# A change to a kernel

A Trainium2 kernel in Tile. Each change is traced through the code before it is run; then its result is given, and at the end why.

## The reference

~~~python
import numpy as np
import jax
import jax.numpy as jnp
def _softmax(x, axis=-1):
    return jax.nn.softmax(x, axis=axis)
def _gelu(x):
    return jax.nn.gelu(x, approximate=True)
def _silu(x):
    return jax.nn.silu(x)
def _sigmoid(x):
    return jax.nn.sigmoid(x)
def _layernorm(x, axis=-1, eps=1e-05):
    m = jnp.mean(x, axis=axis, keepdims=True)
    v = jnp.var(x, axis=axis, keepdims=True)
    return (x - m) / jnp.sqrt(v + eps)
def _scatter_add(tgt, idx, src, axis=0):
    return tgt.at[idx].add(src)
def _segment_sum(src, seg, n):
    return jax.ops.segment_sum(src, seg, n)
kernel_name = 'mk_seq_preln_d1_jaxref_r8_dd3721'
def setup_inputs(seed: int=0):
    np.random.seed(seed)
    _w = jnp.asarray
    def _L0_attn_setup():
        import jax, jax.numpy as jnp
        import numpy as np
        B, L, D_IN, D_OUT, H, WIN = (1, 256, 128, 128, 16, 64)
        D_H = D_OUT // H
        key = jax.random.key(seed)
        ks = jax.random.split(key, 5)
        s = 0.02
        return {'x': jax.random.normal(ks[0], (B, L, D_IN), dtype=jnp.float32), 'Wq': jax.random.normal(ks[1], (D_IN, D_OUT), dtype=jnp.float32) * s, 'Wk': jax.random.normal(ks[2], (D_IN, D_OUT), dtype=jnp.float32) * s, 'Wv': jax.random.normal(ks[3], (D_IN, D_OUT), dtype=jnp.float32) * s, 'Wo': jax.random.normal(ks[4], (D_OUT, D_IN), dtype=jnp.float32) * s}
    _L0_attn_in = _L0_attn_setup()
    def _L0_ffn_setup():
        import jax, jax.numpy as jnp
        import numpy as np
        TOP_K = 2
        CAPACITY_FACTOR = 1.0
        key = jax.random.key(seed)
        ks = jax.random.split(key, 4)
        sl, bs, hs, ffn, E = (256, 8, 128, 512, 8)
        x = jax.random.normal(ks[0], (sl, bs, hs), dtype=jnp.float32)
        w_router = jax.random.normal(ks[1], (hs, E), dtype=jnp.float32) * 0.02
        w1 = jax.random.normal(ks[2], (E, hs, ffn), dtype=jnp.float32) * 0.02
        w2 = jax.random.normal(ks[3], (E, ffn, hs), dtype=jnp.float32) * 0.02
        bias = jnp.zeros((1, 1, hs), dtype=jnp.float32)
        return {'x': x, 'w_router': w_router, 'w1': w1, 'w2': w2, 'bias': bias}
    _L0_ffn_in = _L0_ffn_setup()
    _d = {'L0_attn_x': _L0_attn_in['x'], 'L0_attn_Wq': _L0_attn_in['Wq'], 'L0_attn_Wk': _L0_attn_in['Wk'], 'L0_attn_Wv': _L0_attn_in['Wv'], 'L0_attn_Wo': _L0_attn_in['Wo'], 'L0_ffn_w_router': _L0_ffn_in['w_router'], 'L0_ffn_w1': _L0_ffn_in['w1'], 'L0_ffn_w2': _L0_ffn_in['w2'], 'L0_ffn_bias': _L0_ffn_in['bias']}
    _x0 = _d['L0_attn_x']
    _d['L0_attn_x'] = jax.random.normal(jax.random.fold_in(jax.random.key(seed), 1), (8, 1024, 128), dtype=_x0.dtype)
    del _x0
    return _d
def reference(L0_attn_x, L0_attn_Wq, L0_attn_Wk, L0_attn_Wv, L0_attn_Wo, L0_ffn_w_router, L0_ffn_w1, L0_ffn_w2, L0_ffn_bias):
    def _L0_attn_ref(x, Wq, Wk, Wv, Wo):
        import jax, jax.numpy as jnp
        import numpy as np
        B, L, D_IN, D_OUT, H, WIN = (1, 256, 128, 128, 16, 64)
        D_H = D_OUT // H
        Bx, Lx, _ = x.shape
        W = min(WIN, Lx)
        scale = D_H ** (-0.5)
        def split_heads(t):
            return t.reshape(Bx, Lx, H, D_H).transpose(0, 2, 1, 3)
        q = split_heads(x @ Wq)
        k = split_heads(x @ Wk)
        v = split_heads(x @ Wv)
        offsets = jnp.arange(W) - (W - 1)
        idx = jnp.arange(Lx)[:, None] + offsets[None, :]
        invalid = idx < 0
        idx = jnp.clip(idx, 0, Lx - 1)
        k_win = jnp.take(k, idx, axis=2)
        v_win = jnp.take(v, idx, axis=2)
        scores = jnp.einsum('bhld,bhlwd->bhlw', q, k_win) * scale
        scores = jnp.where(invalid[None, None, :, :], -jnp.inf, scores)
        attn = jax.nn.softmax(scores, axis=-1)
        ctx = jnp.einsum('bhlw,bhlwd->bhld', attn, v_win)
        ctx = ctx.transpose(0, 2, 1, 3).reshape(Bx, Lx, D_OUT)
        return ctx @ Wo
    def _L0_ffn_ref(x, w_router, w1, w2, bias):
        import jax, jax.numpy as jnp
        import numpy as np
        TOP_K = 2
        CAPACITY_FACTOR = 1.0
        sl, bs, hs = x.shape
        E = w_router.shape[1]
        xf = x.reshape(-1, hs)
        T = xf.shape[0]
        capacity = int(CAPACITY_FACTOR * TOP_K * T / E)
        scores = jax.nn.softmax(xf @ w_router, axis=-1)
        expert_weights, top_experts = jax.lax.top_k(scores, TOP_K)
        flat_e = top_experts.reshape(-1)
        flat_w = expert_weights.reshape(-1)
        N = flat_e.shape[0]
        order = jnp.argsort(flat_e, stable=True)
        bin_ids = flat_e[order]
        tpe = jnp.zeros((E,), jnp.int32).at[flat_e].add(1)
        starts = jnp.cumsum(tpe) - tpe
        offsets = jnp.arange(N) - starts[bin_ids]
        valid = offsets < capacity
        slot = jnp.where(valid, bin_ids * capacity + offsets, E * capacity)
        src = order // TOP_K
        xb = jnp.zeros((E * capacity + 1, hs), x.dtype).at[slot].set(xf[src])
        xb = xb[:-1].reshape(E, capacity, hs)
        h = jax.nn.gelu(jnp.einsum('ech,ehf->ecf', xb, w1))
        y = jnp.einsum('ecf,efh->ech', h, w2).reshape(E * capacity, hs)
        yv = jnp.where(valid[:, None], y[jnp.minimum(slot, E * capacity - 1)], 0.0)
        out = jnp.zeros((T, hs), x.dtype).at[src].add(flat_w[order][:, None] * yv)
        return out.reshape(sl, bs, hs) + bias
    x = L0_attn_x
    x = x + _L0_attn_ref(_layernorm(x, axis=-1), L0_attn_Wq, L0_attn_Wk, L0_attn_Wv, L0_attn_Wo)
    x = x + _L0_ffn_ref(_layernorm(x, axis=-1), L0_ffn_w_router, L0_ffn_w1, L0_ffn_w2, L0_ffn_bias)
    return x
_drawn_inputs = setup_inputs
def setup_inputs(seed=0):
    import zlib
    import numpy as np
    out = dict(_drawn_inputs(seed))
    spreads = {'L0_ffn_bias': (0.0, 0.1)}
    factors = {'L0_attn_Wq': 8.0,
     'L0_attn_Wk': 8.0,
     'L0_attn_Wv': 8.0,
     'L0_attn_Wo': 7.971,
     'L0_ffn_w_router': 5.303,
     'L0_ffn_w1': 4.756,
     'L0_ffn_w2': 4.689}
    for name, (base, spread) in spreads.items():
        noise = np.random.default_rng([zlib.crc32(name.encode()), seed]).standard_normal(out[name].shape)
        drawn = base * np.exp(spread * noise) if base else spread * noise
        out[name] = jnp.asarray(drawn.astype(out[name].dtype))
    for name, factor in factors.items():
        out[name] = (out[name] * factor).astype(out[name].dtype)
    return out
~~~

## The kernel

This version passes the check below. Parts that the changes do not touch are left out, as marked.

~~~python
from collections import defaultdict, deque
from contextlib import ExitStack
import concourse.bass as bass
import concourse.tile as tile
from concourse import mybir
from concourse.masks import make_identity
from concourse._compat import with_exitstack
F32 = mybir.dt.float32
BF16 = mybir.dt.bfloat16
I32 = mybir.dt.int32
AF = mybir.ActivationFunctionType
ALU = mybir.AluOpType
AX = mybir.AxisListType
PSUM = bass.MemoryType.PSUM
DRAM = bass.MemoryType.DRAM
P = 128
D = 128
H = 16
DH = D // H
WIN = 64
E = 8
TOP_K = 2
FFN = 512
W = D + 4
EPS = 1e-5
NEG = -1.0e30
NQ = 4
# ... lines 28 to 31 left out
def bc(ap, n):
    return ap.unsqueeze(2).to_broadcast([ap.shape[0], ap.shape[1], n])
def bc_mid(ap, n):
    return ap.unsqueeze(1).to_broadcast([ap.shape[0], n, ap.shape[1]])
@with_exitstack
def kernel_body(
# ... lines 38 to 48 left out
    out: bass.AP,
):
    nc = tc.nc
    B, L, _ = x.shape
    NJ = L // P
    NT = B * NJ
    T = B * L
    CAP = TOP_K * T // E
    NSLOT = E * CAP
    NS = CAP // P
    NW = 2 * NJ
    LP = L + WIN
    HALF = L // 2
    KB = WIN + 32
    SCALE = DH ** -0.5
    const = ctx.enter_context(tc.tile_pool(name="const", bufs=1))
    big = ctx.enter_context(tc.tile_pool(name="big", bufs=1))
    wpool = ctx.enter_context(tc.tile_pool(name="wpool", bufs=2))
    dram = ctx.enter_context(tc.tile_pool(name="dram", bufs=1, space=DRAM))
    xb = dram.tile([NSLOT, W], F32, tag="xb", name="xb")
    acc = dram.tile([T + CAP, D], F32, tag="acc", name="acc")
    def apart(put, group):
        tc.declare_no_dep(put.ins, group=group, reason="no two of them write one row")
        tc.add_to_no_dep_group(group, put.ins)
    def after(ins, of):
        tc.add_manual_dep(
            ins, of.name,
            mybir.DependencyInfo(mybir.DependencyClass.Sync, mybir.DependencyReason.DATA),
            reason="a transfer in step with the tiles",
        )
    def load_w(e):
        w1_sb = wpool.tile([P, FFN], F32, tag="w1", name=f"w1_{e}")
        w2_sb = wpool.tile([P, FFN // P, D], F32, tag="w2", name=f"w2_{e}")
        nc.sync.dma_start(out=w1_sb, in_=w1[e])
        nc.sync.dma_start(out=w2_sb, in_=w2[e].rearrange("(c p) d -> p c d", p=P))
# ... lines 84 to 89 stand in the diff
        a1 = ph.enter_context(tc.tile_pool(name="a1", bufs=1))
        a2 = ph.enter_context(tc.tile_pool(name="a2", bufs=2))
        a3 = ph.enter_context(tc.tile_pool(name="a3", bufs=3))
        ps_u = ph.enter_context(tc.tile_pool(name="ps_u", bufs=3, space=PSUM))
# ... lines 94 to 106 stand in the diff
        wo_sb = c1.tile([P, D + E], F32, tag="wo", name="wo_sb")
        wr_sb = c1.tile([P, E], F32, tag="wr", name="wr_sb")
        bias_sb = c1.tile([P, D], F32, tag="bias", name="bias_sb")
        for t_sb, t_in in (
            (wq_in, wq), (wk_in, wk), (wv_sb[:, 0:D], wv), (wo_sb[:, 0:D], wo),
            (wr_sb, w_router),
        ):
            nc.scalar.dma_start(out=t_sb, in_=t_in)
# ... lines 115 to 120 stand in the diff
        mt_32 = m32[:, KB : KB + 2 * P].rearrange("p (a k) -> p a k", a=2)
        mtf_32 = m32[:, KB + 2 * P : KB + 4 * P].rearrange("p (a k) -> p a k", a=2)
        pad_32 = m32[:, KB + 4 * P :]
        nc.gpsimd.memset(m32, 0.0)
        def select(t, cmp, base, pattern, mult):
            nc.gpsimd.affine_select(
                out=t, in_=t, compare_op=cmp, fill=NEG, base=base,
                pattern=pattern, channel_multiplier=mult,
# ... lines 129 to 135 left out
        select(pad_32, ALU.is_ge, -WIN, [[1, KB]], 32)
        i32s = c1.tile([P, 32], F32, tag="i32s", name="i32s")
        nc.vector.tensor_reduce(
            out=i32s, in_=ident.rearrange("p (g q) -> p q g", g=4), axis=AX.X, op=ALU.add
        )
        i32 = c1.tile([P, 8, 32], BF16, tag="i32", name="i32")
# ... lines 142 to 152 stand in the diff
        nc.vector.tensor_copy(padq, bc(i32s[:, 0:4], 32))
        ms = c1.tile([P, 4, KB], BF16, tag="ms", name="ms")
        mt = c1.tile([P, 2, 2, P], BF16, tag="mt", name="mt")
        padk = c1.tile([P, 4, KB], BF16, tag="padk", name="padk")
        def masks():
# ... lines 158 to 164 left out
            nc.vector.tensor_copy(ms, bc_mid(mall[:, 0:KB], 4))
# ... lines 166 to 168 left out
            nc.vector.tensor_copy(padk, bc_mid(mall[:, KB + 4 * P : 2 * KB + 4 * P], 4))
        wq_sb = c1.tile([P, D], F32, tag="wq", name="wq_sb")
        wk_sb = c1.tile([P, D], F32, tag="wk", name="wk_sb")
        def permute():
            for t_sb, t_in in ((wq_sb, wq_in), (wk_sb, wk_in)):
                nc.scalar.copy(
                    t_sb.rearrange("p (g d r) -> p g d r", g=NQ, r=4),
                    t_in.rearrange("p (g r d) -> p g d r", g=NQ, r=4),
                )
        lt = c1.tile([P, P], F32, tag="lt", name="lt")
        ones = c1.tile([P, P], F32, tag="ones", name="ones")
        nc.gpsimd.memset(ones, 1.0)
# ... lines 181 to 191 stand in the diff
                out=lt, in_=lt, compare_op=ALU.is_gt, fill=-1.0, base=0,
                pattern=[[1, P]], channel_multiplier=-1,
            )
            for e in range(E):
                nc.gpsimd.memset(rev[:, e : e + 1], float(E - e))
                nc.gpsimd.memset(taken[0][:, e : e + 1], float(e * CAP))
                nc.gpsimd.memset(limit[:, e : e + 1], float((e + 1) * CAP))
            for n, t in go_on.items():
                nc.gpsimd.memset(t, 1.0)
                nc.gpsimd.memset(t[:, 0::n], 0.0)
# ... lines 202 to 212 stand in the diff
            nc.tensor.transpose(pw[:, 1, :], wo_sb[:, 0:D], ident)
            wc = wv_sb[:, D:]
            nc.vector.tensor_scalar(wc, pw[:, 0, 0:E], -1.0 / D, None, ALU.mult)
            nc.vector.tensor_tensor(wc, wc, wr_sb, ALU.add)
            woT = a1.tile([P, D], F32, tag="ln_sq", name="woT")
            nc.vector.tensor_copy(woT, pw[:, 1, :])
# ... lines 219 to 245 stand in the diff
        nc.gpsimd.memset(qbd_b[1], 0.0)
        for i in range(2):
            nc.gpsimd.memset(mx_b[i], 0.0)
        class Norm:
            def __init__(self, n, name):
                self.n, self.name = n, name
                self.nm, self.v, self.r, self.nmr = (
                    a2.tile([P, n], F32, tag=f"ln_{k}{n}", name=f"{k}_{name}")
# ... lines 254 to 257 left out
            def root(self, on):
                v, y = self.v, self.r
                h, t = (
                    a2.tile([P, self.n], F32, tag=f"ln_{k}{self.n}", name=f"{k}_{self.name}")
                    for k in ("h", "t")
                )
                nc.vector.tensor_scalar(v, v, 1.0 / D, EPS, ALU.mult, ALU.add)
                yi = y.bitcast(I32)
                nc.vector.tensor_scalar(yi, v.bitcast(I32), 1, None, ALU.logical_shift_right)
                nc.vector.tensor_scalar(yi, yi, -1, 0x5F3759DF, ALU.mult, ALU.add)
                on.tensor_scalar(h, v, -0.5, None, ALU.mult)
                for _ in range(3):
                    on.tensor_tensor(t, y, y, ALU.mult)
                    on.tensor_tensor(t, t, h, ALU.mult)
                    if on is nc.vector:
                        on.scalar_tensor_tensor(y, t, 1.5, y, op0=ALU.add, op1=ALU.mult)
                    else:
                        on.tensor_scalar(t, t, 1.5, None, ALU.add)
                        on.tensor_tensor(y, t, y, ALU.mult)
            def rooted(self):
                nc.vector.tensor_tensor(self.nmr, self.nm, self.r, ALU.mult)
        class Cols:
# ... lines 280 to 294 left out
            def apply(self, rows, out, tiles):
                for j in tiles:
                    nc.scalar.activation(
                        out[:, j], rows[:, j], AF.Identity, bias=self.nmr[:, j : j + 1],
                        scale=self.r[:, j : j + 1],
# ... lines 300 to 303 left out
        xns, qts, ctxs, stds, logits_x = {}, {}, {}, {}, {}
# ... lines 305 to 307 left out
        def turn(b, i):
            pt = ps_t.tile([P, 4, P], F32, tag="pt", name=f"tp_x{b}_{i}")
            for k in range(4):
                nc.tensor.transpose(pt[:, k, :], xns[b][:, 4 * i + k, :], ident)
            nc.vector.tensor_copy(
                xnt_b[b % 2][:, WIN + i * HALF : WIN + (i + 1) * HALF],
                pt.rearrange("p k t -> p (k t)"),
            )
        def queries(b, i):
            if i == 0:
                qts[b] = a2.tile([P, L], F32, tag="qt", name=f"qt_{b}")
            pq = ps_t.tile([P, 512], F32, tag="pt", name=f"pq_{b}_{i}")
# ... lines 320 to 323 left out
            nc.vector.tensor_scalar(
                qts[b][:, i * HALF : (i + 1) * HALF], pq, SCALE, None, ALU.mult
            )
        def keys(b, i):
            pcols = slice(WIN + i * HALF, WIN + (i + 1) * HALF)
            pk = ps_t.tile([P, 512], F32, tag="pt", name=f"pk_{b}_{i}")
            nc.tensor.matmul(pk, lhsT=wk_sb, rhs=xnt_b[b % 2][:, pcols], start=True, stop=True)
            nc.vector.tensor_copy(kt_b[b % 2][:, pcols], pk)
        def values(b, i):
            t0, m = 3 * i, min(3, NJ - 3 * i)
            pv = ps_t.tile([P, 3, D + E], F32, tag="pt", name=f"pv_{b}_{i}")[:, 0:m]
            for k in range(m):
                w0 = WIN + (t0 + k) * P
                nc.tensor.matmul(
                    pv[:, k, :], lhsT=xnt_b[b % 2][:, w0 : w0 + P], rhs=wv_sb,
                    start=True, stop=True,
                )
            if i == 0:
                logits_x[b] = a3.tile([P, NJ, E], F32, tag="lgx", name=f"lgx_{b}")
            nc.vector.tensor_tensor(
                logits_x[b][:, t0 : t0 + m], pv[:, :, D:], bc(stds[b][:, t0 : t0 + m], E),
                ALU.mult,
            )
            for k in range(m):
                own = vbd[:, 2 * (t0 + k) + 1]
# ... lines 349 to 357 stand in the diff
            nc.sync.dma_start(out=wins[64:P, 2 * t0 : 2 * (t0 + m) - 1 : 2], in_=wins[0:64, own])
            up = m if t0 + m < NJ else m - 1
            nc.sync.dma_start(
                out=wins[0:64, 2 * t0 + 2 : 2 * (t0 + up) + 1 : 2],
                in_=wins[64:P, 2 * t0 + 1 : 2 * (t0 + up) : 2],
            )
        def spread(b, i):
            qt, kt, qbd, kbd = qts[b], kt_b[b % 2], qbd_b[i], kbd_b[i]
            for r in range(4):
                nc.sync.dma_start(
                    out=qbd[r::4, r, :], in_=qt[r::4, i * HALF : (i + 1) * HALF]
                )
                nc.sync.dma_start(
                    out=kbd[r::4, r, :], in_=kt[r::4, i * HALF : (i + 1) * HALF + WIN]
# ... lines 372 to 379 stand in the diff
            units = [
                ps_u.tile([P, 2, 512], F32, tag="u", name=f"s_{b}_{j}_{u}") for u in range(2)
            ]
            def place(g, qs):
                return units[g // 2][qs, g % 2, 0 : 4 * KB].rearrange("p (r k) -> p r k", r=4)
            for g in range(NQ):
                nc.tensor.matmul(
                    place(g, slice(0, P)),
                    lhsT=i32[quad(g), 0:4, :].rearrange("p n q -> p (n q)"), rhs=ms[quad(g)],
                    start=True, stop=False, skip_group_check=True, tile_position=(32 * g, 0),
                )
            if j == 0:
                for g in range(NQ):
                    nc.tensor.matmul(
                        place(g, slice(0, P)),
                        lhsT=padq[quad(g)].rearrange("p n q -> p (n q)"), rhs=padk[quad(g)],
                        start=False, stop=False, skip_group_check=True,
                        tile_position=(32 * g, 0),
                    )
            for blk in range(4):
                for g in range(NQ):
                    q0 = j * P + 32 * blk
                    nc.tensor.matmul(
                        place(g, slice(32 * blk, 32 * (blk + 1))),
                        lhsT=qt[quad(g), q0 : q0 + 32],
                        rhs=kbd[quad(g), :, c0 + 32 * blk : c0 + 32 * blk + KB],
                        start=False, stop=True, skip_group_check=True,
                        tile_position=(32 * g, 32 * blk),
# ... lines 408 to 428 stand in the diff
            pr = a2.tile([P, NQ, 2, 4, 64], F32, tag="pr", name=f"pr_{b}_{j}")
            units = [
                ps_u.tile([P, 2, 2, 4, 64], F32, tag="u", name=f"t_{b}_{j}_{u}")
                for u in range(2)
            ]
            for hq in range(2):
                for g in range(NQ):
                    to = units[g // 2][:, g % 2, :, :, 32 * hq : 32 * (hq + 1)]
                    if j:
                        nc.tensor.matmul(
                            to, lhsT=mt[quad(g), 0, hq, :],
                            rhs=i32[quad(g)].rearrange("p (w r) q -> p w r q", w=2),
                            start=hq == 0, stop=False, skip_group_check=True,
                            tile_position=(32 * g, 0),
                        )
                        continue
                    for w in range(2):
                        nc.tensor.matmul(
                            to[:, w], lhsT=mt[quad(g), 1 - w, hq, :], rhs=i32[quad(g), 0:4],
                            start=hq == 0 and w == 0, stop=False, skip_group_check=True,
                            tile_position=(32 * g, 0),
                        )
            for w in range(2):
                q0 = j * P + 64 * w
                c0 = q0 % HALF
                for g in range(NQ):
                    nc.tensor.matmul(
                        units[g // 2][:, g % 2, w], lhsT=kt[quad(g), q0 : q0 + P],
                        rhs=qbd[quad(g), :, c0 : c0 + 64],
                        start=False, stop=False, skip_group_check=True,
# ... lines 459 to 495 stand in the diff
            def __init__(self, b, j0, j1, norm, alone=False):
                self.b, self.j0, self.n, self.alone = b, j0, j1 - j0, alone
                self.name = f"{b}_{j0}"
                self.rows = xrow[b][:, j0:j1]
                self.norm = norm
                self.lg = self.small("lg", E)
            def small(self, tag, *shape, dtype=F32):
                name = f"{tag}_{self.name}"
                if self.alone:
                    return a1.tile(
                        [P, self.n, *shape], dtype, tag=f"{tag}_{self.j0}", name=name
                    )
                if (tag, self.b) not in whole:
                    whole[tag, self.b] = (a3 if tag == "xn2" else a2).tile(
                        [P, NJ, *shape], dtype, tag=tag, name=name
                    )
                return whole[tag, self.b][:, self.j0 : self.j0 + self.n]
            def out(self, i, m):
                po = ps_t.tile([P, 3, D + E], F32, tag="pt", name=f"po_{self.name}_{i}")[:, 0:m]
                for k in range(m):
                    t0 = (self.j0 + i + k) * P
                    nc.tensor.matmul(
                        po[:, k, :], lhsT=ctxs[self.b][:, t0 : t0 + P], rhs=wo_sb,
                        start=True, stop=True,
                    )
                rows = self.rows[:, i : i + m]
                nc.vector.tensor_tensor(rows, po[:, :, 0:D], rows, ALU.add)
                nc.vector.tensor_tensor(
                    self.lg[:, i : i + m], po[:, :, D:],
                    logits_x[self.b][:, self.j0 + i : self.j0 + i + m], ALU.add,
                )
            def mean(self):
                self.norm.mean(self.rows)
            def squares(self, tiles):
                self.norm.squares(self.rows, tiles)
            def apply(self, tiles):
                if tiles[0] == 0:
# ... lines 533 to 544 stand in the diff
                nc.vector.tensor_tensor(self.pe, self.lg, bc(self.norm.r, E), ALU.mult)
                nc.vector.tensor_reduce(out=self.lmx, in_=self.pe, axis=AX.X, op=ALU.max)
                nc.vector.tensor_tensor(self.pe, self.pe, bc(self.lmx, E), ALU.subtract)
                nc.scalar.activation(self.pe, self.pe, AF.Exp)
            def choose(self, k):
                n, pe, xe2 = self.n, self.pe, self.xe2
                if k == 0:
                    t0 = self.b * NJ + self.j0
                    nc.gpsimd.tensor_copy(xe2[:, :, D + 3], tok[:, t0 : t0 + n])
                    nc.vector.tensor_reduce(out=self.lsum, in_=pe, axis=AX.X, op=ALU.add)
                    nc.vector.reciprocal(self.lsum, self.lsum)
                    nc.vector.tensor_tensor(pe, pe, bc(self.lsum, E), ALU.mult)
                    self.hot = [self.small("oh0", E), self.small("oh1", E)]
                top = xe2[:, :, D + k]
                nc.vector.tensor_reduce(out=top, in_=pe, axis=AX.X, op=ALU.max)
                rk = self.small(f"rk{k}", E)
                nc.vector.tensor_tensor(rk, pe, bc(top, E), ALU.is_equal)
                nc.vector.tensor_tensor(rk, rk, bc_mid(rev, n), ALU.mult)
                r1 = xe2[:, :, D + 2] if k == 0 else self.small("r1")
                nc.vector.tensor_reduce(out=r1, in_=rk, axis=AX.X, op=ALU.max)
                oh = self.hot[k]
                nc.vector.tensor_tensor(oh, rk, bc(r1, E), ALU.is_equal)
                if k == 0:
                    nc.vector.scalar_tensor_tensor(
                        pe, oh, -2.0, pe, op0=ALU.mult, op1=ALU.add
                    )
                else:
                    self.both = self.small("both", E)
                    nc.vector.tensor_tensor(self.both, self.hot[0], self.hot[1], ALU.add)
            def count(self):
                self.pc = ps_t.tile([P, 2, NJ * E], F32, tag="pt", name=f"pc_{self.name}")
                both = self.both.rearrange("p j e -> p e j")
                for i, by in enumerate((lt, ones)):
                    nc.tensor.matmul(
                        self.pc[:, i, 0 : self.n * E].rearrange("p (e j) -> p e j", e=E),
                        lhsT=by, rhs=both, start=True, stop=True,
                    )
            def place(self):
                n = self.n
                later, total = (self.pc[:, i, 0 : n * E] for i in range(2))
                now, then = (taken[(Piece.counted + i) % 2] for i in range(2))
                Piece.counted += 1
                upto = a2.tile([P, E * n], F32, tag=f"upto{n}", name=f"upto_{self.name}")
                nc.vector.tensor_tensor_scan(upto, go_on[n], total, 0.0, ALU.mult, ALU.add)
                pos = self.small("pos", E)
                later, upto = (t.rearrange("p (e j) -> p e j", e=E) for t in (later, upto))
                nc.vector.tensor_tensor(pos.rearrange("p j e -> p e j"), later, upto, ALU.add)
                nc.vector.tensor_tensor(then, now, upto[:, :, n - 1], ALU.add)
                nc.vector.tensor_tensor(pos, pos, bc_mid(now, n), ALU.add)
                over = self.small("over", E)
                nc.vector.tensor_tensor(over, pos, bc_mid(limit, n), ALU.is_ge)
                nc.vector.scalar_tensor_tensor(
                    pos, over, float(4 * NSLOT), pos, op0=ALU.mult, op1=ALU.add
                )
                self.pos = pos
            def slots(self):
                slots = []
                for k in range(TOP_K):
                    nc.vector.tensor_tensor(self.hot[k], self.hot[k], self.pos, ALU.mult)
                    sl = self.small(f"sl{k}")
                    nc.vector.tensor_reduce(out=sl, in_=self.hot[k], axis=AX.X, op=ALU.add)
                    si = self.small(f"si{k}", dtype=I32)
                    nc.vector.tensor_copy(si, sl)
                    slots.append(si)
# ... lines 609 to 615 stand in the diff
                ins = nc.gpsimd.indirect_dma_start(
                    out=xb[:, :],
                    out_offset=bass.IndirectOffsetOnAxis(ap=slot, axis=0),
                    in_=row,
                    in_offset=None,
                    bounds_check=NSLOT - 1,
                    oob_is_err=False,
                )
                apart(ins, "xb")
                if behind is not None:
                    after(ins.ins, behind.ins)
        plan = defaultdict(list)
        def at(b, j, call, *args):
            plan[b * NJ + j].append((call, args))
        firsts, seconds = {}, {}
        def first_norm(b, name):
            start_row(b)
            firsts[b] = Norm(NJ, name).cols(0, NJ)
        def pair_norm(b):
            start_row(b + 3)
            both = Norm(2 * NJ, f"p{b}")
            firsts[b + 3] = both.cols(NJ, NJ)
            seconds[b] = [both.cols(0, NJ)]
        def begin(b, j0, j1, alone=False):
            norm = seconds[b].pop() if j1 - j0 == NJ else Norm(j1 - j0, f"f{b}_{j0}").cols(
                0, j1 - j0
            )
            seconds[b, j0] = Piece(b, j0, j1, norm, alone)
        def of(b, j0, what, *args):
            getattr(seconds[b, j0], what)(*args)
        def mean_first(b):
            firsts[b].mean(xrow[b])
        def squares_first(b, tiles):
            firsts[b].squares(xrow[b], tiles)
# ... lines 650 to 725 left out
        def half(b, j0, *steps):
# ... lines 727 to 792 left out
        for i in range(2):
            n0 = Norm(4, f"a0_{i}").cols(0, 4)
            halves.append((n0, xrow[0][:, 4 * i : 4 * i + 4], xns[0][:, 4 * i : 4 * i + 4]))
        def half_norm(i, stage):
            n0, rows, out_ = halves[i]
            if stage == 0:
                n0.mean(rows)
                n0.squares(rows, FOUR[0])
            else:
                n0.norm.root(nc.vector)
                n0.norm.rooted()
                n0.apply(rows, out_, FOUR[0])
# ... lines 805 to 817 left out
        for half_vbd in (vbd[:, 0:NJ], vbd[:, NJ:]):
            after(nc.gpsimd.memset(half_vbd, 0.0).ins, normed.ins)
        late_constants()
        load_x(2)
        tiles = [(b, j) for b in range(B) for j in range(NJ)]
        scores(0, 0)
        turn(0, 1)
        values(0, 0)
        mxt = turn_max(0, 0)
        todo = None
        for i, (b, j) in enumerate(tiles):
# ... lines 829 to 844 stand in the diff
            if todo is not None:
                attend(*todo)
            pr, mxt, done = probs(b, j, mxt, ahead)
            todo = (b, j, pr)
# ... lines 849 to 858 stand in the diff
        f2 = ph.enter_context(tc.tile_pool(name="f2", bufs=2))
        f3 = ph.enter_context(tc.tile_pool(name="f3", bufs=3))
        f4 = ph.enter_context(tc.tile_pool(name="f4", bufs=8))
        ps_tr = ph.enter_context(tc.tile_pool(name="ps_tr", bufs=2, space=PSUM))
        ps_h = ph.enter_context(tc.tile_pool(name="ps_h", bufs=4, space=PSUM))
        ps_y = ph.enter_context(tc.tile_pool(name="ps_y", bufs=2, space=PSUM))
        ws, xes, gates, dests = {}, {}, {}, {}
# ... lines 866 to 885 stand in the diff
            for k in range(4):
                nc.tensor.transpose(pt[:, k, :], xes[e][:, 4 * g + k, 0:D], ident)
            xt = f3.tile([P, 512], F32, tag="xt", name=f"xts_{e}_{g}")
            nc.vector.tensor_copy(xt, pt.rearrange("p k t -> p (k t)"))
            return xt
        def stage_h(e, g, xt):
            hT = f3.tile([P, NC, 512], F32, tag="hT", name=f"hT_{e}_{g}")
            for c in range(NC):
                hp = ps_h.tile([P, 512], F32, tag="h", name=f"hp_{e}_{g}_{c}")
# ... lines 895 to 899 left out
        def stage_y(e, g, hT):
            yp = ps_y.tile([P, 4, D], F32, tag="y", name=f"yp_{e}_{g}")
# ... lines 902 to 907 left out
            ye = f4.tile([P, 4, D], F32, tag="ye", name=f"ye_{e}_{g}")
            nc.vector.tensor_tensor(ye, yp, bc(gates[e][:, 4 * g : 4 * g + 4], D), ALU.mult)
            for k in range(4):
                n = 4 * g + k
                put = nc.gpsimd.indirect_dma_start(
                    out=acc[:, :],
                    out_offset=bass.IndirectOffsetOnAxis(ap=dests[e][:, n : n + 1], axis=0),
                    in_=ye[:, k, :],
                    in_offset=None,
                    bounds_check=T + CAP - 1,
                    oob_is_err=True,
                    compute_op=ALU.add,
# ... lines 920 to 936 left out
        step = T // 8
        for i in range(8):
            rows = slice(i * step, (i + 1) * step)
# ... lines 940 to 949 left out
def kernel(**inputs):
# ... lines 951 to 957 left out
    for name in _INS:
        a = _np.ascontiguousarray(inputs[name])
        arrays[f"in_{name}_dram"] = a
        args.append(nc.dram_tensor(f"in_{name}_dram", a.shape, _mybir.dt.from_np(a.dtype), kind="ExternalInput").ap())
    for i, (shape, dtype) in enumerate(_OUTS):
        dt = _mybir.dt.from_np(_np.dtype(dtype))
        args.append(nc.dram_tensor(f"out_{i}_dram", shape, dt, kind="ExternalOutput").ap())
# ... lines 965 to 969 left out
~~~

## The check

Each version is built for the chip and then run in the instruction-level simulator with its race detector on. The run must end, and the outputs must be finite and agree with the reference within bounds. A version can fail by a data race, a semaphore race, a deadlock, NaN or inf, wrong values, a read of memory that it has not written, or a refusal by the build. The simulator fills memory that was never written with NaN and refuses most reads of bytes that still belong to an earlier tile. Tile gives a tile its slot at its first write; tiles of one tag take their slots in the order in which the code first writes them, while other ready work may be reordered; a deadlock over slots is found when the kernel is built.

## Change 1, to the kernel above

~~~diff
--- before.py
+++ after.py
@@ -84,6 +84,8 @@
         return w1_sb, w2_sb
     ident = const.tile([P, P], F32, tag="ident", name="ident")
     spare = const.tile([P, NS], F32, tag="spare", name="spare")
+    place_of = const.tile([P, NS], F32, tag="placeof", name="place_of")
+    taken = [const.tile([P, E], F32, tag=f"taken{i}", name=f"taken{i}") for i in range(2)]
     with ExitStack() as ph:
         c1 = ph.enter_context(tc.tile_pool(name="c1", bufs=1))
         xr = ph.enter_context(tc.tile_pool(name="xr", bufs=5))
@@ -94,13 +96,14 @@
         ps_t = ph.enter_context(tc.tile_pool(name="ps_t", bufs=2, space=PSUM))
         ph.enter_context(tc.manual_schedule(engines={PE_, DVE_, ACT_, POOL_}))
         xrow = {}
-        def load_x(b):
+        def load_x(b, part=slice(0, 8)):
             if b < B:
-                xrow[b] = xr.tile([P, NJ, D], F32, tag="x", name=f"x_{b}")
+                if b not in xrow:
+                    xrow[b] = xr.tile([P, NJ, D], F32, tag="x", name=f"x_{b}")
                 x_b = x[b].rearrange("(j p) d -> p j d", p=P)
-                for half in (slice(0, 4), slice(4, 8)) if b == 0 else (slice(0, 8),):
-                    nc.sync.dma_start(out=xrow[b][:, half], in_=x_b[:, half])
-        load_x(0)
+                nc.sync.dma_start(out=xrow[b][:, part], in_=x_b[:, part])
+        load_x(0, slice(0, 4))
+        load_x(0, slice(4, 8))
         wq_in = c1.tile([P, D], F32, tag="wqi", name="wq_in")
         wk_in = c1.tile([P, D], F32, tag="wki", name="wk_in")
         wv_sb = c1.tile([P, D + E], F32, tag="wv", name="wv_sb")
@@ -115,6 +118,8 @@
         nc.scalar.dma_start(
             out=bias_sb, in_=bias.rearrange("a b d -> (a b) d").to_broadcast([P, D])
         )
+        nothing = c1.tile([P, 1], F32, tag="nothing", name="nothing")
+        nc.vector.memset(nothing, 0.0)
         make_identity(nc, ident)
         m32 = c1.tile([32, 4 * P + 2 * KB], F32, tag="m32", name="m32")
         ms_32 = m32[:, 0:KB]
@@ -142,11 +147,14 @@
         nc.vector.tensor_copy(i32, bc_mid(i32s, 8))
         i32f = c1.tile([32, 4, 32], F32, tag="i32f", name="i32f")
         nc.vector.tensor_copy(i32f, bc_mid(i32s[0:32], 4))
-        selr = c1.tile([P, 4], F32, tag="selr", name="selr")
-        nc.vector.tensor_tensor(selr, i32s[:, 0:4], i32s[:, 4:8], ALU.add)
-        nc.vector.tensor_tensor(selr, selr, i32s[:, 8:12], ALU.add)
-        sel = c1.tile([P, 4, P], BF16, tag="sel", name="sel")
-        nc.vector.tensor_scalar(sel, bc(selr, P), -1.0, None, ALU.mult)
+        less = c1.tile([P, P], BF16, tag="less", name="less")
+        nc.vector.memset(less, -1.0)
+        even, odd = (c1.tile([P, 1], F32, tag=t, name=t) for t in ("even", "odd"))
+        nc.vector.tensor_reduce(
+            out=even, in_=ident.rearrange("p (a s d) -> p s a d", s=2, d=DH)[:, 0],
+            axis=AX.XY, op=ALU.add,
+        )
+        nc.vector.tensor_scalar(odd, even, -1.0, 1.0, ALU.mult, ALU.add)
         ident_b = c1.tile([P, P], BF16, tag="identb", name="ident_b")
         nc.vector.tensor_copy(ident_b, ident)
         padq = c1.tile([P, 4, 32], BF16, tag="padq", name="padq")
@@ -181,11 +189,9 @@
         rev = c1.tile([P, E], F32, tag="rev", name="rev")
         limit = c1.tile([P, E], F32, tag="limit", name="limit")
         tok = c1.tile([P, NT], F32, tag="tok", name="tok")
-        zeros = c1.tile([P, W], F32, tag="zeros", name="zeros")
         go_on = {
             n: c1.tile([P, E * n], F32, tag=f"goon{n}", name=f"go_on{n}") for n in (2, 4, 8)
         }
-        taken = [c1.tile([P, E], F32, tag=f"taken{i}", name=f"taken{i}") for i in range(2)]
         def late_constants():
             nc.gpsimd.memset(lt, 0.0)
             nc.gpsimd.affine_select(
@@ -202,11 +208,10 @@
             tok_i = c1.tile([P, NT], I32, tag="toki", name="tok_i")
             nc.gpsimd.iota(tok_i, pattern=[[P, NT]], base=0, channel_multiplier=1)
             nc.gpsimd.tensor_copy(tok, tok_i)
-            nc.gpsimd.memset(zeros, 0.0)
             slot_i = c1.tile([P, NS], I32, tag="sloti", name="slot_i")
             nc.gpsimd.iota(slot_i, pattern=[[1, NS]], base=T, channel_multiplier=NS)
             nc.gpsimd.tensor_copy(spare, slot_i)
-            nc.gpsimd.memset(zeros[:, W - 1 :], float(4 * T))
+            nc.gpsimd.tensor_scalar(place_of, spare, float(-T), None, ALU.add)
         def router_weights():
             pw = ps_t.tile([P, 2, P], F32, tag="pt", name="pw_mean")
             nc.tensor.matmul(pw[:, 0, 0:E], lhsT=ones, rhs=wr_sb, start=True, stop=True)
@@ -219,27 +224,20 @@
             pw2 = ps_t.tile([P, E], F32, tag="pt", name="pw_out")
             nc.tensor.matmul(pw2, lhsT=woT, rhs=wc, start=True, stop=True)
             nc.vector.tensor_copy(wo_sb[:, D:], pw2)
-        def clear_xb(e):
-            nc.scalar.dma_start(
-                out=xb[e * CAP : (e + 1) * CAP, :].rearrange("(p n) d -> p n d", p=P),
-                in_=bc_mid(zeros, NS),
-            )
         kt_b, kbd_b, qbd_b, xnt_b, mx_b = [], [], [], [], []
         for i in range(2):
             xnt_b.append(a1.tile([P, LP], F32, tag=f"xnt{i}", name=f"xnt{i}"))
             kt_b.append(a1.tile([P, LP], F32, tag=f"kt{i}", name=f"kt{i}"))
             kbd_b.append(a1.tile([P, 4, HALF + WIN], F32, tag=f"kbd{i}", name=f"kbd{i}"))
             qbd_b.append(a1.tile([P, 4, HALF], F32, tag=f"qbd{i}", name=f"qbd{i}"))
-            mx_b.append(a1.tile([P, NQ, 32], F32, tag=f"mx{i}", name=f"mx{i}"))
+            mx_b.append(a1.tile([P, 4, NQ, 32], F32, tag=f"mx{i}", name=f"mx{i}"))
             nc.gpsimd.memset(xnt_b[i][:, 0:WIN], 0.0)
             nc.gpsimd.memset(kt_b[i][:, 0:WIN], 0.0)
-        vbd = a1.tile([P, NW, NQ, 4, 32], F32, tag="vbd", name="vbd")
-        obd = a1.tile([P, 4, 32], F32, tag="obd", name="obd")
+        vbd = a1.tile([P, NW, NQ, 2, 32], F32, tag="vbd", name="vbd")
+        obd = a1.tile([P, 2, 32], F32, tag="obd", name="obd")
         nc.gpsimd.memset(obd, 0.0)
-        for r in range(4):
-            nc.gpsimd.memset(obd[:, r, DH * r : DH * (r + 1)], 1.0)
-        nothing = c1.tile([P, 1], F32, tag="nothing", name="nothing")
-        nc.vector.memset(nothing, 0.0)
+        for r in range(2):
+            nc.gpsimd.memset(obd[:, r, 16 * r : 16 * (r + 1)], 1.0)
         def clear(t):
             flat = t.rearrange("p r k -> p (r k)")
             nc.scalar.copy(flat, nothing.to_broadcast([P, flat.shape[1]]))
@@ -349,9 +347,9 @@
                 nc.scalar.copy(
                     bass.AP(
                         tensor=own.tensor, offset=own.offset,
-                        ap=[list(own.ap[0]), [P, NQ], [32 + DH, 4], [1, DH]],
+                        ap=[list(own.ap[0]), [64, NQ], [32 + 16, 2], [1, 16]],
                     ),
-                    pv[:, k, 0:D].rearrange("p (g r d) -> p g r d", g=NQ, r=4),
+                    pv[:, k, 0:D].rearrange("p (g r d) -> p g r d", g=NQ, r=2),
                 )
             wins = vbd.rearrange("p w g r c -> p w (g r c)")
             own = slice(2 * t0 + 1, 2 * (t0 + m), 2)
@@ -372,8 +370,19 @@
                 )
         def quad(g):
             return slice(32 * g, 32 * (g + 1))
-        def upper(mx):
-            return mx.rearrange("p g c -> p (g c)").bitcast(BF16)[:, 1::2]
+        def part_of(mx, k):
+            step = NQ * 32 + 1
+            return bass.AP(
+                tensor=mx.tensor, offset=mx.offset + 4 * k,
+                ap=[list(mx.ap[0]), [32, NQ], [step, 4]],
+            )
+        def top_of(mx, k):
+            words = mx.rearrange("p r g c -> p (r g c)").bitcast(BF16)
+            step = NQ * 32 + 1
+            return bass.AP(
+                tensor=words.tensor, offset=words.offset + 8 * k + 1,
+                ap=[list(words.ap[0]), [64, NQ], [2 * step, 4]],
+            )
         def scores(b, j):
             c0 = (j % 4) * P
             qt, kbd, mx = qts[b], kbd_b[j // 4], mx_b[j % 2]
@@ -408,21 +417,23 @@
                     )
             for u in range(2):
                 nc.vector.tensor_reduce(
-                    out=mx[:, 2 * u : 2 * u + 2, 0:4],
+                    out=part_of(mx, 0)[:, 2 * u : 2 * u + 2],
                     in_=units[u][:, :, 0 : 4 * KB].rearrange("p g (r k) -> p g r k", r=4),
                     axis=AX.X, op=ALU.max,
                 )
-            top = upper(mx).rearrange("p (g c) -> p g c", g=NQ)
             for k in range(2):
-                part = slice(4 * k, 4 * k + 4)
                 nc.vector.tensor_tensor(
-                    mx[:, :, 4 * k + 4 : 4 * k + 8], mx[:, :, part], top[:, :, part], ALU.subtract
+                    part_of(mx, k + 1), part_of(mx, k), top_of(mx, k), ALU.subtract
                 )
         def turn_max(b, j):
-            pm = ps_t.tile([P, P], BF16, tag="pt", name=f"pm_{b}_{j}")
-            nc.tensor.transpose(pm, upper(mx_b[j % 2]), ident_b)
-            mxt = a2.tile([P, 2, 64], BF16, tag="mxt", name=f"mxt_{b}_{j}")
-            nc.scalar.copy(mxt.rearrange("p w q -> p (w q)"), pm)
+            pm = ps_t.tile([P, 4, P], BF16, tag="pt", name=f"pm_{b}_{j}")
+            for r in range(4):
+                tops = mx_b[j % 2][:, r].rearrange("p g c -> p (g c)").bitcast(BF16)[:, 1::2]
+                nc.tensor.transpose(pm[:, r, :], tops, ident_b)
+            mxt = a2.tile([P, 4, 2, 64], BF16, tag="mxt", name=f"mxt_{b}_{j}")
+            nc.scalar.copy(
+                mxt.rearrange("p r w q -> p (r w q)"), pm.rearrange("p r q -> p (r q)")
+            )
             return mxt
         def probs(b, j, mxt, ahead):
             kt, qbd = kt_b[b % 2], qbd_b[j // 4]
@@ -459,37 +470,42 @@
                         tile_position=(32 * g, 0),
                     )
             mxt_ahead = turn_max(*ahead) if ahead else None
-            for r in range(4):
-                for g in range(NQ):
-                    done = nc.tensor.matmul(
-                        units[g // 2][:, g % 2, :, r, :], lhsT=sel[quad(g), r, :],
-                        rhs=mxt[quad(g)], start=False, stop=True, skip_group_check=True,
-                        tile_position=(32 * g, 0),
-                    )
+            for g in range(NQ):
+                done = nc.tensor.matmul(
+                    units[g // 2][:, g % 2], lhsT=less[quad(g)],
+                    rhs=mxt[quad(g)].rearrange("p r w q -> p w r q"), start=False, stop=True,
+                    skip_group_check=True, tile_position=(32 * g, 0),
+                )
             for u in range(2):
                 nc.scalar.activation(pr[:, 2 * u : 2 * u + 2], units[u], AF.Exp)
             return pr, mxt_ahead, done
         def attend(b, j, pr):
-            av = ps_t.tile([P, 2, P], F32, tag="pt", name=f"av_{b}_{j}")
+            av = ps_t.tile([P, 2, 2, 2, 64], F32, tag="pt", name=f"av_{b}_{j}")
             for w in range(2):
-                for r in range(4):
+                for k in range(2):
                     for g in range(NQ):
                         nc.tensor.matmul(
-                            av[quad(g), 0, 64 * w : 64 * (w + 1)],
-                            lhsT=vbd[:, 2 * j + w, g, r, :], rhs=pr[:, g, w, r, :],
-                            start=r == 0, stop=r == 3,
+                            av[quad(g), 0, w], lhsT=vbd[:, 2 * j + w, g, k, :],
+                            rhs=pr[:, g, w, 2 * k : 2 * k + 2, :], start=k == 0, stop=k == 1,
                             skip_group_check=True, tile_position=(0, 32 * g),
                         )
-            for r in range(4):
+            for k in range(2):
                 for g in range(NQ):
-                    nc.tensor.matmul(
-                        av[quad(g), 1, :], lhsT=obd[:, r, :], rhs=pr[:, g, :, r, :],
-                        start=r == 0, stop=r == 3,
+                    last = nc.tensor.matmul(
+                        av[quad(g), 1], lhsT=obd[:, k, :], rhs=pr[:, g, :, 2 * k : 2 * k + 2, :],
+                        start=k == 0, stop=k == 1,
                         skip_group_check=True, tile_position=(0, 32 * g),
                     )
+            own = a2.tile([P, 2, 2, 64], F32, tag="own", name=f"own_{b}_{j}")
+            nc.scalar.activation(own, av[:, :, :, 0], AF.Copy, scale=even)
+            nc.vector.scalar_tensor_tensor(
+                own, av[:, :, :, 1], odd, own, op0=ALU.mult, op1=ALU.add
+            )
             rd = a3.tile([P, P], F32, tag="rd", name=f"rd_{b}_{j}")
-            nc.vector.reciprocal(rd, av[:, 1])
-            nc.vector.tensor_tensor(ctxs[b][:, j * P : (j + 1) * P], av[:, 0], rd, ALU.mult)
+            num, den = (own[:, i].rearrange("p w q -> p (w q)") for i in range(2))
+            nc.vector.reciprocal(rd, den)
+            nc.vector.tensor_tensor(ctxs[b][:, j * P : (j + 1) * P], num, rd, ALU.mult)
+            return last
         whole, puts = {}, deque()
         class Piece:
             counted = 0
@@ -533,12 +549,12 @@
                     self.xe2 = self.small("xn2", W)
                 self.norm.apply(self.rows, self.xe2[:, :, 0:D], tiles)
             def keep(self):
-                t0 = self.b * L + self.j0 * P
-                nc.gpsimd.tensor_tensor(self.rows, self.rows, bc_mid(bias_sb, self.n), ALU.add)
-                nc.sync.dma_start(
-                    out=acc[t0 : t0 + self.n * P, :].rearrange("(j p) d -> p j d", p=P),
-                    in_=self.rows,
-                )
+                for j in range(0, self.n, 2):
+                    t0, rows = self.b * L + (self.j0 + j) * P, self.rows[:, j : j + 2]
+                    nc.gpsimd.tensor_tensor(rows, rows, bc_mid(bias_sb, 2), ALU.add)
+                    nc.sync.dma_start(
+                        out=acc[t0 : t0 + 2 * P, :].rearrange("(j p) d -> p j d", p=P), in_=rows
+                    )
             def softmax(self):
                 n = self.n
                 self.lmx, self.pe, self.lsum = self.small("lmx"), self.lg, self.small("lsum")
@@ -609,7 +625,9 @@
                 for j in range(self.n):
                     for k in range(TOP_K):
                         puts.append((self.xe2[:, j, :], slots[k][:, j : j + 1]))
+        at_last = None
         def put(n, behind=None):
+            behind = behind or at_last
             while n and puts:
                 n -= 1
                 row, slot = puts.popleft()
@@ -829,16 +847,8 @@
             if j == 0:
                 ctxs[b] = a2.tile([P, L], F32, tag="ctx", name=f"ctx_{b}")
                 spread(b, 1) if b else None
-            if j == 2:
-                load_x(b + 3)
-            if b == 0 and j:
-                clear_xb(j - 1)
-            if b == 0 and j == NJ - 1:
-                clear_xb(j)
-                nc.scalar.dma_start(
-                    out=acc[T:, :].rearrange("(p n) d -> p n d", p=P),
-                    in_=bc_mid(zeros[:, 0:D], NS),
-                )
+            if 2 <= j < 6:
+                load_x(b + 3, slice(2 * j - 4, 2 * j - 2))
             ahead = tiles[i + 1] if i + 1 < len(tiles) else None
             if ahead:
                 scores(*ahead)
@@ -849,10 +859,11 @@
             put(3 if b >= 5 else 2, done)
             for call, args in plan[i]:
                 call(*args)
-        attend(*todo)
+        at_last = attend(*todo)
         while ends:
             ends = [e for e in ends if go(e, 1)]
         put(len(puts))
+        counted = Piece.counted
     NG = CAP // 512
     NC = FFN // P
     with ExitStack() as ph:
@@ -866,20 +877,29 @@
         def load_e(e):
             ws[e] = load_w(e)
             xe = f2.tile([P, NS, W], F32, tag="xe", name=f"xe_{e}")
-            nc.sync.dma_start(
-                out=xe, in_=xb[e * CAP : (e + 1) * CAP, :].rearrange("(p n) d -> p n d", p=P)
-            )
+            xb_e = xb[e * CAP : (e + 1) * CAP, :].rearrange("(p n) d -> p n d", p=P)
+            step = 4 if e == 0 else NS
+            for n in range(0, NS, step):
+                nc.sync.dma_start(out=xe[:, n : n + step], in_=xb_e[:, n : n + step])
             xes[e] = xe
         def route_e(e):
             g0, g1, r0, tk = (xes[e][:, :, D + i] for i in range(4))
             gt = f4.tile([P, NS], F32, tag="gt", name=f"gt_{e}")
             first = f2.tile([P, NS], F32, tag="first", name=f"first_{e}")
             dest = f4.tile([P, NS], I32, tag="dest", name=f"dest_{e}")
+            filled = f2.tile([P, NS], I32, tag="filled", name=f"filled_{e}")
+            row = f2.tile([P, NS], F32, tag="row", name=f"row_{e}")
             nc.vector.tensor_scalar(first, r0, float(E - e), None, ALU.is_equal)
             nc.vector.tensor_tensor(gt, g0, g1, ALU.subtract)
             nc.vector.tensor_tensor(gt, gt, first, ALU.mult)
             nc.vector.tensor_tensor(gt, gt, g1, ALU.add)
-            nc.vector.tensor_tensor(dest, tk, spare, ALU.min)
+            count = taken[counted % 2][:, e : e + 1]
+            nc.vector.tensor_scalar(
+                filled, place_of, float(e * CAP), count, ALU.add, ALU.is_lt
+            )
+            nc.vector.tensor_copy(row, spare)
+            nc.vector.copy_predicated(row, filled, tk)
+            nc.vector.tensor_copy(dest, row)
             gates[e], dests[e] = gt, dest
         def stage_t(e, g):
             pt = ps_tr.tile([P, 4, P], F32, tag="tr", name=f"xt_{e}_{g}")
~~~

### Trace

1. The hunks, in order.
   - `place_of` and `taken` enter `const`.
   - `load_x` loads in parts.
   - `nothing` moves up.
   - `sel`/`selr` become `less`, `even`, `odd`.
   - `zeros`, `clear_xb` and the clear of `acc[T:, :]` go; `place_of` is computed.
   - `mx` grows to [P,4,NQ,32]; `vbd` and `obd` pair the heads.
   - `part_of`/`top_of` replace `upper`; `turn_max` makes four transposes; `probs` subtracts the maxima with one matmul per quad.
   - `attend` is rebuilt with `own`.
   - `keep` works by two tiles; `put` gains `at_last`; row loads spread over j=2..5.
   - `load_e` splits for e=0; `route_e` builds `dest` through a predicate.

2. Row loads. `if 2 <= j < 6: load_x(b + 3, slice(2 * j - 4, 2 * j - 2))` gives 0:2, 2:4, 4:6, 6:8, so all eight tiles are covered. Row 0 gets 0:4 and 4:8; `load_x(2)` uses the default 0:8. `xrow[b]` is created once. Could a norm of row b+3 be traced before j=5? `pair_norm(b)` joins it to row b's second norm, which needs `attend` of row b's last tiles, one row later. The plan's lines are left out, so the exact step is unseen.

3. Maxima. `part_of(mx,k)` addresses word r·129 + 32g + 4k, which is plane r, column 32g+4k+r. The last is 387+96+8=491 of 512. `top_of` counts bf16: 8k+1 + 64g + 258r, the upper half of that same word. The other words hold zero from `nc.gpsimd.memset(mx_b[i], 0.0)`. After transposing plane r, quad g has values only on partitions 32g+4k+r for k=0,1,2. `less` is -1 everywhere, so its 32-row matmul subtracts the three parts of head r and no other head. `rhs` reordered to (w,r,q) matches `units` [P,2,4,64]: 512 columns, one bank.

4. `pm` is [P,4,P] bf16, 1 KiB, in one bank. Each transpose writes 128 adjacent 2-byte elements from an aligned start, the form the Trainium skill's PSUM page gives as landing each element at its own address. Each clears bits in the bank, but none accumulates, so earlier planes keep their data.

5. `vbd`. The copy steps [64,NQ],[48,2],[1,16]: pair k lands at 64g+32k+16k, inside its 32-wide block at columns 16k..16k+15. Widths are 4·2·32=256 per window, and the `wins` transfers flatten it whole. The zeros elsewhere come from the `vbd[:, 0:NJ]` and `vbd[:, NJ:]` memsets. `obd` puts ones at the same columns. Consistent.

6. `attend`. `av` is 2·2·2·64=512 fp32, exactly one bank. For w=0, k=0 starts and k=1 adds; then w=1, k=0 starts and clears the quadrant's bits. Does that spoil w=0? Its group is finished, and only bits are cleared, not data, by the PSUM page. The denominators start after the numerators end. Different g use different quadrants.

7. The selection. Channel c of a quad belongs to head 2k+s with k=c//16, s=(c//8)%2. `even` reduces `ident` over (a,d) at s=0, giving 1 for s=0 channels. `own` is av[...,0]·even + av[...,1]·odd, so each channel takes its own head. The denominator is positive in both halves. `scalar_tensor_tensor` has one PSUM tensor input and one SBUF one; `odd` is a pointer scalar, which does not count. The ScalarE and VectorE accesses to `av` are ordered through `own` and by Tile's bank tracking. Legal.

8. Space. `vbd` falls from 32768 to 16384 bytes; `mx` grows 1536 per buffer, `mxt` 768 per buffer, `own` adds 2048. The total shrinks in phase one.

9. `keep` steps by two; visible sizes are 2, 4 and 8 by `go_on`, all even. `behind or at_last` reads the enclosing name after `at_last = attend(*todo)`; `last` is a matmul, so `.ins` exists.

10. Removed clears. Who writes an `xb` row that no token takes? Nobody now. CAP is 2·8192/8=2048, exactly the mean load, so some expert overflows and another is left short; its tail rows are NaN when `load_e` reads them. Followed onward: `g0`, `g1`, `r0`, `tk` are NaN there, hence `gt`. For `dest`, `place_of` = p·NS+n, the slot number of the "(p n)" layout; `taken` starts at e·CAP and `then` adds the counts, so `place_of + e*CAP < count` is exactly the filled test. `Piece.counted` has been advanced after the last `then`, so `taken[counted % 2]` is the final one, and it lives in `const`. `copy_predicated` leaves `spare` where unfilled, so a NaN `tk` never becomes an index. `place_of` comes after `spare` on the same engine.

11. Can NaN of a tail row reach a real token? `stage_t` uses `nc.tensor.transpose`. As plain arithmetic with the identity, NaN·0 would poison all 128 columns of the block. The Trainium skill calls it a transpose mode that writes the input dtype uncast, which points to movement of data; it does not expressly state NaN behaviour. If it moves data, NaN stays in its slot's column, then in its row of `yp` and `ye`, and goes to `acc[T + place]`.

12. Those spare rows of `acc` are now unwritten before the accumulating transfer reads them. The sum is NaN, but the final loop covers rows i·T/8, i<8, so only rows below T leave. The bounds check T+CAP-1 holds. The read is of unwritten DRAM, which the simulator answers with NaN.

13. Ordering. `load_e`'s partial reads of `xb` still depend on the scatters; the removed clears were only earlier writers of the same tile. `spare` repeats across experts, as accumulations into rows that nobody reads out.

14. Weighing. Attention algebra and PSUM flags hold. The riskiest access is `load_e`'s read of unfilled rows, with the transpose after it; `nc.vector.copy_predicated(row, filled, tk)` confines it to spare rows if transposes move data. The forecast is a pass, with NaN spread or flagged on the way as the main alternative.

Verdict before the run: it passes the check (chance of passing: 59 in 100).

### Result

The version produced NaN or inf.

~~~text
NonfiniteError: xb_66 has 6336 nan elements, 2.34375%
~~~

## Trying a fix

Step 10 found it. In `xb_66`, 6336 is 48 rows of W = 132; 2.34375% makes the base 270336 = 2048·132, one expert's block of CAP rows. Step 12's `acc[T:, :]` also lost its clear. Both need the removed clears; predicated `dest` stays.

~~~diff
--- before.py
+++ after.py
@@ -190,4 +190,5 @@
         limit = c1.tile([P, E], F32, tag="limit", name="limit")
         tok = c1.tile([P, NT], F32, tag="tok", name="tok")
+        zeros = c1.tile([P, W], F32, tag="zeros", name="zeros")
         go_on = {
             n: c1.tile([P, E * n], F32, tag=f"goon{n}", name=f"go_on{n}") for n in (2, 4, 8)
@@ -209,4 +210,5 @@
             nc.gpsimd.iota(tok_i, pattern=[[P, NT]], base=0, channel_multiplier=1)
             nc.gpsimd.tensor_copy(tok, tok_i)
+            nc.gpsimd.memset(zeros, 0.0)
             slot_i = c1.tile([P, NS], I32, tag="sloti", name="slot_i")
             nc.gpsimd.iota(slot_i, pattern=[[1, NS]], base=T, channel_multiplier=NS)
@@ -225,4 +227,9 @@
             nc.tensor.matmul(pw2, lhsT=woT, rhs=wc, start=True, stop=True)
             nc.vector.tensor_copy(wo_sb[:, D:], pw2)
+        def clear_xb(e):
+            nc.scalar.dma_start(
+                out=xb[e * CAP : (e + 1) * CAP, :].rearrange("(p n) d -> p n d", p=P),
+                in_=bc_mid(zeros, NS),
+            )
         kt_b, kbd_b, qbd_b, xnt_b, mx_b = [], [], [], [], []
         for i in range(2):
@@ -850,4 +857,12 @@
             if 2 <= j < 6:
                 load_x(b + 3, slice(2 * j - 4, 2 * j - 2))
+            if b == 0 and j:
+                clear_xb(j - 1)
+            if b == 0 and j == NJ - 1:
+                clear_xb(j)
+                nc.scalar.dma_start(
+                    out=acc[T:, :].rearrange("(p n) d -> p n d", p=P),
+                    in_=bc_mid(zeros[:, 0:D], NS),
+                )
             ahead = tiles[i + 1] if i + 1 < len(tiles) else None
             if ahead:
~~~

Every row of `xb` and the spare rows of `acc` are written before any read, at the places the passing kernel used, outside the scatters' no-dependency group. Unfilled rows become zero and need no marker, since `filled` picks `spare`. `zeros` costs 528 bytes per partition, far less than `vbd` gave back. What remains is a fault hidden behind the stop, in `copy_predicated` or the final values. Chance of passing: 86 in 100.

The patched version passed the check.

The pass confirms that unfilled `xb` rows were the fault, and the restored clears cure it; the patched version was not run on a chip. No run tested the `acc[T:, :]` clear alone. "Both need the removed clears" is too strong: for `xb` any write before the reads would do, such as zeros scattered into unfilled slots, and no run showed that `acc[T:, :]` needs one. The patch gives up dropping the clears and their transfers, while the predicated `dest` and paired heads stay.

## Why change 1 failed

The check's text says that DRAM never written holds NaN, and the message shows that a NaN met on the way fails the run. A plain DMA read such as `load_e`'s therefore needs every row that it covers written, whatever is selected from it later. Before the change, `clear_xb` supplied that.

Chip harm is unclear: stale DRAM bytes may be finite, and bad rows end in spare rows of `acc` if the transpose confines a NaN (not run).

The trace in hindsight. Step 10 saw that `load_e` reads an untaken row as NaN. Steps 11 and 12 asked only whether NaN could reach a real token or leave the kernel. Step 14 named NaN flagged on the way, but only as the alternative, and wrongly forecast a pass. The check's text also rejects NaN or inf and a read of memory the version has not written. So `nc.sync.dma_start(out=xe[:, n : n + step], in_=xb_e[:, n : n + step])` already breaks that rule, whatever `nc.tensor.transpose` or `copy_predicated` does later. Containment was weighed as if the output counted most.

Step 12's second unwritten read, the accumulation into `acc[T:, :]`, was stated and passed because those rows do not leave; no run showed that it needs a clear. The patched version clears them as well. The counts in steps 3, 6 and 8 hold on recounting.

To carry over. When a change removes the clearing of a scatter target, compare the rows that the scatter surely fills with the rows read back: under this check a plain DMA read that covers a row never written fails, even if a later predicate discards that row.
